# A change to a kernel

A Trainium2 kernel in raw Bass. Each change is traced through the code before it is run; then its result is given, and at the end why.

## The inputs

The reference program's inputs, by name, type and shape:

~~~text
L0_attn_a_x: float32 [2, 1024, 128]
L0_attn_a_w_qkv: float32 [384, 128]
L0_attn_a_w_proj: float32 [128, 128]
L0_attn_a_b_proj: float32 [128]
L0_attn_a_lambda_q1: float32 [4]
L0_attn_a_lambda_k1: float32 [4]
L0_attn_a_lambda_q2: float32 [4]
L0_attn_a_lambda_k2: float32 [4]
L0_attn_a_sub_norm_w: float32 [8]
L0_attn_b_Wq: float32 [128, 128]
L0_attn_b_Wk: float32 [128, 128]
L0_attn_b_Wv: float32 [128, 128]
L0_attn_b_Wo: float32 [128, 128]
L0_attn_b_bo: float32 [128]
L0_ffn_centroids: float32 [64, 128]
L0_ffn_expert_biases: float32 [64]
L0_ffn_Ws_up: float32 [128, 64]
L0_ffn_Ws_down: float32 [64, 128]
L0_ffn_W_up: float32 [64, 128, 64]
L0_ffn_W_down: float32 [64, 64, 128]
~~~

## The kernel

This version passes the check below. Parts that the changes do not touch are left out, as marked.

~~~python
from contextlib import ExitStack
import numpy as np
import concourse.bass as bass
from concourse import mybir
F32 = mybir.dt.float32
F32R = mybir.dt.float32r
BF16 = mybir.dt.bfloat16
ALU = mybir.AluOpType
ACT = mybir.ActivationFunctionType
AX_X = mybir.AxisListType.X
P = 128
BATCH, SEQ, DIM = 2, 1024, 128
NT = BATCH * SEQ // P
TB = SEQ // P
TOK = BATCH * SEQ
BANK = 512
NCH = TOK // BANK
SHIFTS = 4 * BANK // P
LN_EPS = 1e-5
HEADS_A = 16
HD_A = DIM // HEADS_A // 2
SUBS = 2 * HEADS_A
R = 4
GPB = SUBS // R
NG = BATCH * GPB
VD = 2 * HD_A
SCALE_A = HD_A ** -0.5
LAMBDA_INIT = 0.8 - 0.6 * float(np.exp(-0.3 * 0))
EPS_A = 1e-5
Q_SLOTS = (0, 0, 0, 1, 2, 1)
K_SLOTS = (2, 1, 0, 0, 0, 1)
SHIFT_ROW = HD_A * len(Q_SLOTS)
STRIP = 32
STACK_WRITES = 16 * 2 * (len(Q_SLOTS) + 1)
MAX_LOADS = 16 * 2 * R
QPG = 2 * TB
NQ = NG * QPG
LEAD = 12
BODY = 2 * QPG
HEAD_Q = 4
PRING = 4
SCORE_ORDER = (1, 3, 0, 2)
def max_tile(a):
    half, j = a // (2 * TB), a // 2 % TB
    return 2 * (j // 4) + a % 2, 4 * half + j % 4
HEADS_B = 16
HD_B = DIM // HEADS_B
SCALE_B = float(1.0 / np.sqrt(HD_B))
S0 = HEADS_B
S1 = SEQ // S0
E, F, TOPK = 64, 64, 8
PAIRS = E // 2
FULL = PAIRS // 2
WIDES = FULL + 1
LAG = 3
HPLACES = LAG + 1
ZSLOTS = 2
GSLOTS = 3
def max_pass_items():
    index = {}
    for g in range(-LEAD, NQ):
        for key in quad_items(g):
            index[key] = len(index)
    return index
def quad_items(g):
    items = []
    if 0 <= g + LEAD < NQ:
        items.append(("max", g + LEAD, 0))
    if (g + 3) % TB == 0 and 0 <= (g + 3) // TB < 2 * NG:
        items.append(("shift", (g + 3) // TB))
    if 0 <= g + LEAD < NQ:
        items.append(("max", g + LEAD, 1))
    return items
ITEM = max_pass_items()
def output_at(g):
    return (g - 10) // TB if g >= 10 and (g - 10) % TB == 0 and (g - 10) // TB < 2 * NG else None
def score_tiles():
    tiles = {}
    for g in range(NQ + 4):
        for p in range(R):
            if g < NQ:
                tiles["score", g, p] = len(tiles)
            if p == 1 and output_at(g) is not None:
                tiles["out", output_at(g)] = len(tiles)
    return tiles
TILE = score_tiles()
def ring_order(names):
    return {n: i for i, n in enumerate(names)}
A_ITEM = ring_order(["wT"] + [("xT", c) for c in range(NCH)] + [("va", c) for c in range(NCH)] + ["centT"])
D_ITEM = ring_order([("qk", j, c) for c in range(NCH) for j in range(2)])
SIDE = {
    NQ - 12: [("heads_T", 0)], NQ - 11: [("proj", 0), ("stats", ("f", 0))], NQ - 10: [("norm", ("f", 0))],
    NQ - 8: [("x_T", ("f", 0))], NQ - 7: [("affinity", 0)], NQ - 6: [("top", 0)], NQ - 5: [("sum", 0)], NQ - 4: [("gate_T", 0)],
    (0, 1): [("heads_T", 1)], (0, 3): [("proj", 1), ("stats", ("f", 1))], (0, 5): [("norm", ("f", 1))],
    (0, 7): [("x_T", ("f", 1))], (0, 8): [("affinity", 1)], (0, 10): [("top", 1)], (0, 12): [("sum", 1)],
    (0, 14): [("gate_T", 1), ("heads", 1)],
    (1, 2): [("heads_T", 2)], (1, 4): [("proj", 2), ("stats", ("f", 2))], (1, 5): [("y_T", 0), ("stats", ("b", 0))],
    (1, 6): [("norm", ("f", 2))], (1, 7): [("norm", ("b", 0))], (1, 8): [("x_T", ("f", 2))], (1, 9): [("affinity", 2)],
    (1, 10): [("heads_T", 3), ("x_T", ("b", 0))], (1, 11): [("top", 2)], (1, 12): [("proj", 3), ("stats", ("f", 3))],
    (1, 13): [("sum", 2)], (1, 14): [("norm", ("f", 3))], (1, 15): [("gate_T", 2)], (1, 16): [("x_T", ("f", 3))],
    (2, 0): [("affinity", 3)], (2, 2): [("top", 3)], (2, 4): [("sum", 3)], (2, 6): [("gate_T", 3)],
    (4, 1): [("top", 5)], (4, 3): [("sum", 5)], (4, 5): [("gate_T", 5)],
    (6, 1): [("top", 7)], (6, 3): [("sum", 7)], (6, 5): [("gate_T", 7)], (6, 7): [("y_T", 5)],
    (7, 5): [("y_T", 6)],
    (8, 0): [("y_T", 7)],
}
def also(where, *items):
    SIDE[where] = SIDE.get(where, []) + list(items)
for n, b in ((2, 0), (4, 1)):
    c, f = 2 * b + 1, 2 * b + NCH
    also((n, 4), ("y_T", n - 1), ("stats", ("b", c)))
    also((n, 6), ("norm", ("b", c)))
# ... lines 113 to 140 left out
def full_before(g):
    n, w = divmod(g, WIDES)
    return n * FULL + min(w, FULL)
def is_full(g):
    return g % WIDES < FULL
DVE_SIDE = ("proj", "stats", "norm", "y_T", "out_b", "top", "sum")
POOL_SIDE = ("stats", "x_T", "affinity", "top", "sum", "heads")
POOL_BUSY = 6
def works(where, stages):
    return any(st[0] in stages for st in SIDE.get(where, ()))
def low_on_pool(g):
    n, w = divmod(g + 1, WIDES)
    return g >= POOL_BUSY and (works((n, w), DVE_SIDE) and not works((n, w), POOL_SIDE) or not works((n, w), POOL_SIDE) and w % 3 == 0)
def lows_before(g, pool):
    return sum(low_on_pool(k) == pool for k in range(g))
SIDE_STEPS = sorted([k for k in SIDE if isinstance(k, int)]) + sorted([k for k in SIDE if not isinstance(k, int)])
BY_DVE = ("proj", "y_T", "out_b", "gram", "gram_k", "q_k", "energy", "mix_T", "v_mix")
BY_ACT = ("heads_T", "x_T", "affinity", "gate_T", "v_all")
SIDE_ITEMS = [(st, not isinstance(k, int)) for k in SIDE_STEPS for st in SIDE[k] if st[0] in BY_DVE + BY_ACT]
SIDE_ITEM = ring_order([st for st, _ in SIDE_ITEMS])
TAIL_ITEMS = sum(not late for _, late in SIDE_ITEMS)
FREED_DVE = ring_order([st for st, _ in SIDE_ITEMS if st[0] in BY_DVE])
FREED_ACT = ring_order([st for st, _ in SIDE_ITEMS if st[0] in BY_ACT])
SIDE_ORDER = [st for st, _ in SIDE_ITEMS]
LN = ring_order([("a", c) for c in range(NCH)] + [st[1] for k in SIDE_STEPS for st in SIDE[k] if st[0] == "stats"])
def score_banks():
    wide, bank = TILE["score", NQ - LEAD + 1, 0], []
    for n in range(len(TILE)):
        bank.append(4 + n % 3 if n < wide else 3 if n == wide else bank[n - 4])
    before = [max((m for m in range(max(0, n - 8), n) if bank[m] == bank[n]), default=None) for n in range(len(TILE))]
    return bank, before
SCORE_BANK, TILE_BEFORE = score_banks()
TAIL_BANK, SIDE_BANKS = 1, (5, 6, 7)
DOWN_BANK = 4
def side_bank(item):
    n = SIDE_ITEM[item]
    return TAIL_BANK if n < TAIL_ITEMS else SIDE_BANKS[n % 3]
def bank_before(item):
    n = SIDE_ITEM[item]
    return SIDE_ORDER[n - 1] if 0 < n <= TAIL_ITEMS else SIDE_ORDER[n - 3] if n >= TAIL_ITEMS + 3 else None
def chunk_of(key):
    return key[1] % NCH
def hybrid_layer(nc, x, w_qkv, w_proj, b_proj, lam_q1, lam_k1, lam_q2, lam_k2, sub_w,
                 w_q, w_k, w_v, w_o, b_o, cent, e_bias, ws_up, ws_down, w_up, w_down, out):
    ctx = ExitStack()
    with ctx:
        used = {}
        def sb(name, shape, dt=F32, where=ctx):
            used[where] = used.get(where, 0) + int(np.prod(shape[1:])) * (2 if dt == BF16 else 4)
            return where.enter_context(nc.sbuf_tensor(name, shape, dt))
        def sem(name):
            return ctx.enter_context(nc.semaphore(name))
        X = sb("X", [P, NT, DIM])
        XC = sb("XC", [P, NT, DIM])
        SQ = sb("SQ", [P, NT, DIM])
        XT = sb("XT", [P, TOK])
        raw = ExitStack()
        RAWU = sb("RAWU", [P, E * F], where=raw); RAWD = sb("RAWD", [P, PAIRS * DIM], where=raw)
        RAWSU = sb("RAWSU", [P, P], where=raw); RAWSD = sb("RAWSD", [P, DIM], where=raw)
        raw.close()
        WUL = sb("WUL", [P, E * F], F32R); WDL = sb("WDL", [P, PAIRS * DIM], F32R)
        WSUL = sb("WSUL", [P, P], F32R); WSDL = sb("WSDL", [P, DIM], F32R)
        WUH = sb("WUH", [P, E * F], F32R); WDH = sb("WDH", [P, PAIRS * DIM], F32R)
        WSUH = sb("WSUH", [P, P], F32R); WSDH = sb("WSDH", [P, DIM], F32R)
        ident = sb("ident", [P, P]); identb = sb("identb", [P, P], BF16)
        WT = sb("WT", [P, 4, DIM])
        CT = sb("CT", [P, E]); WVT = sb("WVT", [P, DIM])
        T8 = sb("T8", [P, HD_B]); H16 = sb("H16", [P, HEADS_B])
        BLK = sb("BLK", [P, DIM])
        WB = sb("WB", [P, 4, DIM])
        BPROJ = sb("BPROJ", [P, DIM]); BO = sb("BO", [P, DIM]); EBIAS = sb("EBIAS", [P, E])
        SUBW = sb("SUBW", [P, 2, VD])
        LAM = sb("LAM", [P, 4, HD_A]); lam_p = sb("lam_p", [P, 2, HD_A]); lam_s = sb("lam_s", [P, 2])
# ... lines 214 to 216 left out
        POWER = sb("POWER", [P, 1]); MINUS = sb("MINUS", [P, 1])
        top8 = sb("top8", [P, 4, TOPK]); wsum = sb("wsum", [P, 4]); wrec = sb("wrec", [P, 4])
        lam_e = sb("lam_e", [P, 2]); neg_lam = sb("neg_lam", [P, 1])
        VALL = XC[:].rearrange("p t c -> p (t c)").rearrange("p (g t v) -> p g t v", g=NG, t=TB)
        O = XT[:].rearrange("p (g t v) -> p g t v", g=NG, t=TB)
        kept = used[ctx]
        prep = ExitStack()
        PARTS = sb("PARTS", [P, 3, 2, TOK], BF16, where=prep)
        R1 = SQ[:, 0:2 * BANK // DIM, :].rearrange("p t c -> p (t c)").rearrange("p (j n) -> p j n", j=2)
        WQKV = sb("WQKV", [P, 3, DIM], where=prep); WPRJ = sb("WPRJ", [P, DIM], where=prep); CENT = sb("CENT", [E, DIM], where=prep)
        ZEROS = sb("ZEROS", [P, SEQ], BF16, where=prep); ONES = sb("ONES", [P, SEQ], BF16, where=prep)
        prep.close()
        attn = ExitStack()
        PR = sb("PR", [P, PRING, R, BANK], where=attn)
        KB = sb("KB", [P, 2, SEQ], BF16, where=attn)
        QB = sb("QB", [P, 2, SEQ], BF16, where=attn)
        VG = sb("VG", [P, 2, TB, 2, STRIP], where=attn)
        OTS = sb("OTS", [P, 2, BANK], where=attn)
        SHP = sb("SHP", [P, 2, 3 * SHIFTS], BF16, where=attn)
        SHT = sb("SHT", [3 * SHIFTS, 2, P], BF16, where=attn)
        ZERO = sb("ZERO", [P, SHIFTS], where=attn)
        QA = sb("QA", [P, 2, R // 2, SEQ], BF16, where=attn)
        KA = sb("KA", [P, 2, R // 2, BANK], BF16, where=attn)
        NEGMAX = sb("NEGMAX", [P, 2, SHIFTS], where=attn); SHR = sb("SHR", [P, SHIFTS], where=attn)
        OSB = sb("OSB", [P, 2, 4 * R, VD + 1], where=attn)
        ORC = sb("ORC", [P, 4 * R], where=attn); ORT = sb("ORT", [P, 4 * R], where=attn); TM = sb("TM", [P, 4 * R, VD], where=attn)
        attn.close()
        HF = sb("HF", [P, HPLACES, 2, BANK])
        HH = sb("HH", [P, HPLACES, 2, BANK], F32R); HL = sb("HL", [P, HPLACES, 2, BANK], F32R)
        YS = sb("YS", [P, BANK])
        GRAM = sb("GRAM", [P, BATCH, DIM]); GK = sb("GK", [P, BATCH, DIM])
        QK = sb("QK", [P, DIM]); QKR = sb("QKR", [P, HEADS_B])
        EN = sb("EN", [P, HEADS_B]); en_m = sb("en_m", [P, 1]); en_s = sb("en_s", [P, 1]); en_r = sb("en_r", [P, 1])
        MIXT = sb("MIXT", [P, DIM]); MIX = sb("MIX", [P, DIM]); VMIX = sb("VMIX", [P, BATCH, DIM])
        VP = sb("VP", [P, S0, S1]); RT = sb("RT", [P, SEQ])
# ... lines 252 to 254 left out
        XH = sb("XH", [P, TOK], F32R); XL = sb("XL", [P, TOK], F32R)
        CWT = sb("CWT", [E, 2, BANK]); GATE = sb("GATE", [P, GSLOTS, 2, BANK])
        assert used[ctx] <= 207 * 1024, used[ctx]
        CH = SQ[:, TB:TB + 4, 0:E]
        AFF, BI, EX, BR = (SQ[:, j:j + 2, :].rearrange("p t c -> p (t c)").rearrange("p (t e) -> p t e", e=E)
                           for j in (TB + 4, TB + 6, 0, 2))
        PS = ctx.enter_context(nc.psum_tensor("PS", [P, 8, BANK], F32))
        q_stack = nc.dram_tensor("q_stack", (NG, R, STRIP, SEQ), BF16, kind="Internal").ap()
        k_stack = nc.dram_tensor("k_stack", (NG, R, STRIP, SEQ), BF16, kind="Internal").ap()
        gate_d = nc.dram_tensor("gate_d", (2 * NCH, E, BANK), F32, kind="Internal").ap()
        mixed_d = nc.dram_tensor("mixed_d", (BATCH, S0, HD_B, HEADS_B, S1), F32, kind="Internal").ap()
        shift_d = nc.dram_tensor("shift_d", (2, 3, R, BANK), BF16, kind="Internal").ap()
# ... lines 267 to 279 left out
        kb_ld = [sem(f"kb_ld{u}") for u in range(2)]
        m_full, m_free, s_full, p_ready = (sem(n) for n in ("m_full", "m_free", "s_full", "p_ready"))
        av_done, o_evac, o_done, v_cp = (sem(n) for n in ("av_done", "o_evac", "o_done", "v_cp"))
        o_step = sem("o_step")
# ... lines 284 to 300 left out
        def evacuated(item):
            if item in FREED_DVE:
                return side_dve, FREED_DVE[item] + 1
            return side_act, FREED_ACT[item] + 1
        block = ctx.enter_context(nc.Block())
        @block.sync
        def _(sp):
# ... lines 308 to 317 left out
            def fill_shift_rows(b):
                for stack, fill in ((q_stack, ZEROS), (k_stack, ONES)):
                    rows = stack[b * GPB:(b + 1) * GPB, :, SHIFT_ROW:STRIP, :].rearrange("g r s n -> (g r) (s n)")
                    sp.dma_start(rows, fill[:].unsqueeze(1).to_broadcast([P, 2, SEQ])).then_inc(st_w[b], 16)
            def write_parts(b, part):
                for j, (stack, slots) in enumerate(((q_stack, Q_SLOTS), (k_stack, K_SLOTS))):
                    src = PARTS[:, part, j, b * SEQ:(b + 1) * SEQ]
                    places = [c for c, a in enumerate(slots) if a == part]
                    for c in places:
                        rows = stack[b * GPB:(b + 1) * GPB, :, HD_A * c:HD_A * (c + 1), :].rearrange("g r d n -> (g r) d n")
                        sp.dma_start(rows, src).then_inc(st_w[b], 16)
            def write_stacks(b):
                n = 2 * (NCH // BATCH) * (b + 1)
                for part, made in enumerate((qk_hi, qk_mid, qk_lo)):
                    sp.wait_ge(made, n)
                    write_parts(b, part)
# ... lines 334 to 342 left out
            def load_strips(stack, tile, u, g, there):
                sp.dma_start(tile[:, u, :], stack[g].rearrange("r s n -> (r s) n")).then_inc(there, 16)
            def load_max(u, g, keys=True):
                for rp in range(R // 2):
                    for h in range(2):
                        strips = slice(2 * STRIP * h, 2 * STRIP * (h + 1))
                        sp.dma_start(QA[strips, u, rp, :],
                                     q_stack[g, 2 * rp:2 * rp + 2].rearrange("r s n -> (r s) n")).then_inc(qa_ld[u], 16)
                        if not keys:
                            continue
                        sp.dma_start(KA[strips, u, rp, :],
                                     k_stack[g, 2 * rp:2 * rp + 2, :, h * BANK:(h + 1) * BANK].rearrange("r s n -> (r s) n")
                                     ).then_inc(qa_ld[u], 16)
# ... lines 356 to 365 left out
            def shift_rows(s, half):
                u, hs = s % 2, 2 * s + half
                sp.wait_ge(m_free, ITEM["shift", hs] + 1)
                sp.dma_start(shift_d[half].rearrange("a r (t n) -> (a r t) n", n=P), SHT[:, half, :]).then_inc(sh_w, 16)
                sp.wait_ge(sh_w, 48 * s + 16 * (half + 2))
                for r in range(R):
                    lo = STRIP * r + SHIFT_ROW
                    sp.dma_start(QB[lo:lo + 3, u, half * BANK:(half + 1) * BANK], shift_d[half, :, r, :]).then_inc(sh_r, 16)
            def group_loads(s, more):
                u = s % 2
                if s >= 2:
                    sp.wait_ge(s_full, TILE["score", QPG * (s - 1) - 1, R - 1] + 1)
                if s:
                    load_strips(q_stack, QB, u, s, sh_w)
                    load_strips(k_stack, KB, u, s, kb_ld[u])
                for half in range(2):
                    shift_rows(s, half)
                if more:
                    sp.wait_ge(m_full, ITEM["max", QPG * s + QPG - 1, 1] + 1)
                    load_max(u, s + 2)
            for s in range(NG):
                group_loads(s, s < NG - 2)
            rows_out = out.rearrange("b (n p) c -> p (b n) c", p=P)
            def mix_out(b):
                sp.wait_ge(*evacuated(("v_all", 2 * b + 1)))
                sp.dma_start(mixed_d[b].rearrange("i d a j -> (d a) i j"), VP[:]).then_inc(mix_w[b], 16)
            def mix_back(b):
                sp.wait_ge(mix_w[b], 16)
                if b:
                    sp.wait_ge(*evacuated(("out_b", 1)))
                sp.dma_start(RT[:], mixed_d[b].rearrange("i d a j -> (i d) (a j)")).then_inc(mix_r[b], 16)
            def store(c):
                sp.wait_ge(*evacuated(("y_T", NCH + c)))
                sp.dma_start(rows_out[:, 4 * c:4 * c + 4, :], X[:, 4 * c:4 * c + 4, :]).then_inc(stored, 16)
            def write_gates(n):
                sp.wait_ge(*evacuated(("gate_T", n)))
                sp.dma_start(gate_d[n], CWT[:, n % 2, :]).then_inc(gate_w, 16)
            write_gates(0)
            for n in range(2 * NCH):
                sp.wait_ge(gate_w, 16 * (n + 1))
                gates = gate_d[n].rearrange("(w u h) t -> w h u t", u=2, h=2)
                for w in range(FULL):
# ... lines 408 to 415 left out
                    if (n, w) in ((3, 3), (5, 3)):
                        mix_back((n - 3) // 2)
                    if n > NCH and w == 9:
                        store(n - NCH - 1)
                if n < 2 * NCH - 1:
# ... lines 421 to 424 left out
        def _(pool):
            nsteps = [0]
            def link(ins):
                nsteps[0] += 1
                ins.then_inc(pool_step, 1)
                pool.wait_ge(pool_step, nsteps[0])
# ... lines 431 to 441 left out
            def newton(r, t, v, done):
                link(nc.gpsimd.tensor_tensor(t, r, r, op=ALU.mult))
                link(nc.gpsimd.tensor_tensor(t, t, v, op=ALU.mult))
                link(nc.gpsimd.tensor_scalar(t, t, -0.5, 1.5, ALU.mult, ALU.add))
                nc.gpsimd.tensor_tensor(r, r, t, op=ALU.mult).then_inc(done, 1)
            def root_inverse(r, t, v, done):
                link(nc.gpsimd.tensor_tensor(r, v, POWER[:].to_broadcast(list(v.shape)), op=ALU.pow))
                newton(r, t, v, done)
            def root_of(key):
                n = LN[key]
                pool.wait_ge(ln_var, n + 1)
                root_inverse(ln_inv[:, n % 2, :], ln_tmp[:, n % 2, :], ln_ve[:, n % 2, :], ln_r_ok)
            for c in range(NCH):
                root_of(("a", c))
            def low_weights(n, dst, src, hi):
                pool.wait_ge(w_hi, n + 1)
                nc.gpsimd.tensor_tensor(dst[:], src[:], hi[:].bitcast(F32), op=ALU.subtract).then_inc(w_lo, 1)
            def values(u, g):
                pool.wait_ge(a_free, A_ITEM["va", NCH - 1] + 1)
                nc.gpsimd.tensor_copy(
                    VG[:, u, :, :, 0:VD],
                    VALL[:, bass.ds(g, 1), :, :].rearrange("p o t (h d) -> p (o t) h d", d=VD)).then_inc(v_cp, 1)
            def shift_parts(hs):
                pool.wait_ge(m_free, ITEM["max", TB * hs + TB - 1, 1] + 1)
                u, w = hs % 2, SHIFTS
                nc.gpsimd.tensor_tensor(SHP[:, u, 0:w], NEGMAX[:, u, :], ZERO[:], op=ALU.add).then_inc(sh_split, 1)
                pool.wait_ge(sh_split, (4 * hs + 1))
                nc.gpsimd.tensor_tensor(SHR[:], NEGMAX[:, u, :], SHP[:, u, 0:w], op=ALU.subtract).then_inc(sh_split, 1)
                pool.wait_ge(sh_split, (4 * hs + 2))
                nc.gpsimd.tensor_tensor(SHP[:, u, w:2 * w], SHR[:], ZERO[:], op=ALU.add).then_inc(sh_split, 1)
                pool.wait_ge(sh_split, (4 * hs + 3))
                nc.gpsimd.tensor_tensor(SHP[:, u, 2 * w:3 * w], SHR[:], SHP[:, u, w:2 * w], op=ALU.subtract).then_inc(sh_split, 1)
                pool.wait_ge(sh_split, (4 * hs + 4))
# ... lines 475 to 525 left out
            def heads(b):
                pool.wait_ge(v_cp, NG)
                nc.gpsimd.tensor_tensor(
                    XC[:, b * TB:(b + 1) * TB, :].rearrange("p t (g v) -> p t g v", v=2 * VD),
                    O[:, b * GPB:(b + 1) * GPB, :, :].rearrange("p g t v -> p t g v"),
                    SUBW[:].rearrange("p j v -> p (j v)").unsqueeze(1).unsqueeze(1).to_broadcast([P, TB, GPB, 2 * VD]),
                    op=ALU.mult).then_inc(heads_ok, 1)
            for hs in range(1, 2 * NG):
                shift_parts(hs)
                if hs >= 2:
                    output(hs - 2)
                if hs % 2 == 0 and hs < 2 * NG - 2:
                    pool.wait_ge(av_done, TB * hs)
                    values((hs // 2 + 1) % 2, hs // 2 + 1)
                if 2 <= hs < 2 * NG - 1:
                    heads_norm(hs - 2)
                if hs == 2 * NG - 3:
                    heads(0)
            def side(where):
                for stage, arg in SIDE.get(where, ()):
                    if stage == "heads":
                        heads(arg)
                    elif stage == "x_T" and arg[0] == "f":
                        cols = slice(chunk_of(arg) * BANK, (chunk_of(arg) + 1) * BANK)
                        pool.wait_ge(xh_ok, arg[1] + 1)
# ... lines 551 to 567 left out
            def low(g):
                pool.wait_ge(hh_ok, g + 1)
                if g >= HPLACES:
                    pool.wait_ge(down_ok, g - HPLACES + 1)
                k, u = g % HPLACES, 2 if is_full(g) else 1
                nc.gpsimd.tensor_tensor(HL[:, k, 0:u, :], HF[:, k, 0:u, :], HH[:, k, 0:u, :].bitcast(F32),
                                        op=ALU.subtract).then_inc(hl_pool, 1)
            for where in range(NQ - BODY + HEAD_Q, NQ):
                side(where)
                if where == NQ - 11:
                    heads_norm(2 * NG - 3)
            for k in (2 * NG - 2, 2 * NG - 1):
                output(k)
                heads_norm(k)
            for g in range(2 * NCH * WIDES):
                n, w = divmod(g, WIDES)
                side((n, w))
                if g and low_on_pool(g - 1):
                    low(g - 1)
            if low_on_pool(2 * NCH * WIDES - 1):
                low(2 * NCH * WIDES - 1)
        @block.scalar
        def _(act):
            def evac(key, dst, src):
                n = A_ITEM[key]
                act.wait_ge(a_full, n + 1)
                nc.scalar.activation(dst, src(n % 4), ACT.Copy).then_inc(a_free, 1)
# ... lines 595 to 597 left out
            def load_up(part):
                es = slice(part * E // 4, (part + 1) * E // 4)
                act.dma_start(RAWU[:].rearrange("d (e f) -> d e f", f=F)[:, es, :],
                              w_up[es, :, :].rearrange("e d f -> d e f")).then_inc(ld_up, 16)
            def high_and_middle(c):
                cols = slice(c * BANK, (c + 1) * BANK)
                for j in range(2):
                    n = D_ITEM["qk", j, c]
                    act.wait_ge(d_full, n + 1)
                    nc.scalar.activation(PARTS[:, 0, j, cols], PS[:, 4 + n % 4, :], ACT.Copy).then_inc(qk_hi, 1)
                for j in range(2):
                    n = D_ITEM["qk", j, c]
                    act.wait_ge(qk_r1, n + 1)
                    nc.scalar.activation(PARTS[:, 1, j, cols], R1[:, n % 2, :], ACT.Copy).then_inc(qk_mid, 1)
# ... lines 612 to 625 left out
            for rp in range(R // 2):
                for h in range(2):
                    act.dma_start(KA[2 * STRIP * h:2 * STRIP * (h + 1), 0, rp, :],
                                  k_stack[0, 2 * rp:2 * rp + 2, :, h * BANK:(h + 1) * BANK].rearrange("r s n -> (r s) n")
                                  ).then_inc(qa_ld[0], 16)
# ... lines 631 to 642 left out
            def exp_quad(s):
                if s >= PRING:
                    act.wait_ge(av_done, s - (PRING - 1))
                for p, r in enumerate(SCORE_ORDER):
                    n = TILE["score", s, p]
                    act.wait_ge(s_full, n + 1)
                    nc.scalar.activation(PR[:, s % PRING, r, :], PS[:, SCORE_BANK[n], :], ACT.Exp, scale=SCALE_A).then_inc(p_ready, 1)
                    if p == 0 and s >= 9 and (s - 9) % TB == 0:
                        evac_out(s)
                    if p == 1 and output_at(s) is not None:
                        copy_out(output_at(s))
            def evac_out(s):
                k = (s - 9) // TB
                act.wait_ge(av_done, s - 1)
                if k >= 2:
                    act.wait_ge(s_full, TILE["out", k - 2] + 1)
                nc.scalar.activation(OTS[:, k % 2, :], PS[:, 7, :], ACT.Copy).then_inc(o_evac, 1)
            def copy_out(k):
                n = TILE["out", k]
                act.wait_ge(s_full, n + 1)
                if k >= 2:
                    act.wait_ge(o_done, k - 1)
                nc.scalar.activation(OSB[:, k % 2, :, :], PS[:, SCORE_BANK[n], :].rearrange("p (m v) -> p m v", v=STRIP)[:, :, 0:VD + 1],
                                     ACT.Copy).then_inc(p_ready, 1)
            def side_evac(item, dst, src, func=ACT.Copy):
                act.wait_ge(side_full, SIDE_ITEM[item] + 1)
                nc.scalar.activation(dst, src, func).then_inc(side_act, 1)
            def side(where):
                for item in SIDE.get(where, ()):
                    stage, arg = item
                    bank = side_bank(item) if item in SIDE_ITEM else None
                    if stage == "heads_T":
                        side_evac(item, XT[:, arg * BANK:(arg + 1) * BANK], PS[:, bank, :])
                    elif stage == "x_T":
# ... lines 677 to 680 left out
                        if arg[0] == "b":
                            nc.scalar.activation(XT[:, cols], PS[:, bank, :], ACT.Copy).then_inc(side_act, 1)
                        else:
                            nc.scalar.activation(XT[:, cols], PS[:, bank, :], ACT.Copy)
                            nc.scalar.activation(XH[:, cols], PS[:, bank, :], ACT.Copy).then_inc(xh_ok, 1)
                            act.wait_ge(xh_ok, arg[1] + 1)
                            act.sem_inc(side_act, 1)
                    elif stage == "affinity":
                        side_evac(item, AFF, PS[:, bank, 0:4 * E].rearrange("p (t e) -> p t e", e=E))
                        act.wait_ge(*evacuated(item))
                        if isinstance(where, int):
                            nc.scalar.activation(EX, AFF, ACT.Exp, scale=-1.0).then_inc(ex_ok, 1)
                        else:
                            nc.scalar.activation(EX, AFF, ACT.Sigmoid).then_inc(ex_ok, 1)
                    elif stage == "gate_T":
# ... lines 696 to 707 left out
            def high(g):
                if g >= HPLACES:
                    act.wait_ge(down_ok, g - HPLACES + 1)
                if is_full(g):
                    act.wait_ge(hf_ok, full_before(g) + 1)
                else:
                    act.wait_ge(silu_ok, g + 1)
                k, u = g % HPLACES, 2 if is_full(g) else 1
                nc.scalar.activation(HH[:, k, 0:u, :], HF[:, k, 0:u, :], ACT.Copy).then_inc(hh_ok, 1)
            def silu(g):
                act.wait_ge(z_full, g + 1)
                z = 2 * (g % ZSLOTS)
                if is_full(g):
                    nc.scalar.activation(PS[:, z:z + 2, :], PS[:, z:z + 2, :], ACT.Silu).then_inc(silu_ok, 1)
                    return
                if g >= HPLACES:
                    act.wait_ge(hh_ok, g - HPLACES + 1)
                    act.wait_ge(hl_ok, lows_before(g - HPLACES + 1, False))
                    act.wait_ge(hl_pool, lows_before(g - HPLACES + 1, True))
                nc.scalar.activation(HF[:, g % HPLACES, 0, :], PS[:, z, :], ACT.Silu).then_inc(silu_ok, 1)
            def chunk_sum(n):
                act.wait_ge(down_ok, (n + 1) * WIDES)
                nc.scalar.activation(YS[:], PS[:, DOWN_BANK, :], ACT.Copy).then_inc(y_evac, 1)
            for s in range(NQ):
                exp_quad(s)
                side(s)
            silu(0)
            evac_out(NQ + 1)
            silu(1)
            copy_out(2 * NG - 1)
            for g in range(2 * NCH * WIDES):
                n, w = divmod(g, WIDES)
                if n and w == LAG:
                    chunk_sum(n - 1)
                side((n, w))
# ... lines 743 to 750 left out
        def _(dve):
            nsteps = [0]
            def link(ins):
                nsteps[0] += 1
                ins.then_inc(dve_step, 1)
                dve.wait_ge(dve_step, nsteps[0])
            def stats(key):
                n, c = LN[key], chunk_of(key)
                for t in range(4):
                    last = nc.vector.bn_stats(ln_st[:, n % 2, t, :], X[:, 4 * c + t, :])
                link(last)
                for t in range(4):
                    last = nc.vector.bn_aggr(ln_mv[:, n % 2, t, :], ln_st[:, n % 2, t, :])
                link(last)
                nc.vector.tensor_scalar(ln_ve[:, n % 2, :], ln_mv[:, n % 2, :, 1], LN_EPS, None, ALU.add).then_inc(ln_var, 1)
            def norm(key):
                n, c = LN[key], chunk_of(key)
                dve.wait_ge(ln_r_ok, n + 1)
                for t in range(4):
                    last = nc.vector.tensor_scalar(XC[:, 4 * c + t, :], X[:, 4 * c + t, :], ln_mv[:, n % 2, t, 0:1],
                                                   ln_inv[:, n % 2, t:t + 1], ALU.subtract, ALU.mult)
                last.then_inc(ln_xn, 1)
            def rest_and_low(c):
                cols = slice(c * BANK, (c + 1) * BANK)
                for j in range(2):
                    n = D_ITEM["qk", j, c]
                    dve.wait_ge(qk_hi, n + 1)
                    nc.vector.tensor_tensor(R1[:, n % 2, :], PS[:, 4 + n % 4, :], PARTS[:, 0, j, cols], op=ALU.subtract).then_inc(qk_r1, 1)
                for j in range(2):
                    n = D_ITEM["qk", j, c]
                    dve.wait_ge(qk_r1, n + 1)
                    dve.wait_ge(qk_mid, n + 1)
                    nc.vector.tensor_tensor(PARTS[:, 2, j, cols], R1[:, n % 2, :], PARTS[:, 1, j, cols], op=ALU.subtract).then_inc(qk_lo, 1)
                dve.wait_ge(qk_lo, 2 * (c + 1))
# ... lines 785 to 800 left out
            nc.vector.tensor_copy(BLK[:].rearrange("p (a d) -> p a d", d=HD_B),
                                  H16[:].unsqueeze(2).to_broadcast([P, HEADS_B, HD_B])).then_inc(blk_ok, 1)
            def slot(it):
                return 2 * (it % 2)
            def max_quad(s):
                for key in quad_items(s):
                    it = ITEM[key]
                    e = slot(it)
                    dve.wait_ge(m_full, it + 1)
                    if key[0] == "max":
                        ga, a = key[1] // QPG, 2 * (key[1] % QPG) + key[2]
                        hs = 2 * ga + a // (2 * TB)
                        if a % (2 * TB) == 0 and hs >= 2:
                            dve.wait_ge(sh_split, 4 * (hs - 1))
                        r, nt = max_tile(a)
                        col = 4 * r + nt % 4
                        nc.vector.tensor_reduce(NEGMAX[:, hs % 2, col:col + 1], PS[:, e:e + 2, :].rearrange("p b n -> p (b n)"),
                                                axis=AX_X, op=ALU.max, negate=True).then_inc(m_free, 1)
                    else:
                        hs = key[1]
                        if hs >= 2:
                            dve.wait_ge(sh_w, 48 * (hs // 2 - 1) + 16 * (hs % 2 + 2))
                        nc.vector.tensor_copy(SHT[:, hs % 2, :], PS[0:3 * SHIFTS, e, 0:P // 2].bitcast(BF16)).then_inc(m_free, 1)
            for s in range(-LEAD, NQ - BODY + HEAD_Q):
                max_quad(s)
            def gated(g):
                h, k, z = full_before(g), g % HPLACES, 2 * (g % ZSLOTS)
                dve.wait_ge(silu_ok, g + 1)
                dve.wait_ge(gate_ld[h % GSLOTS], 32 * (h // GSLOTS + 1))
                if g >= HPLACES:
                    dve.wait_ge(hh_ok, g - HPLACES + 1)
                    dve.wait_ge(hl_ok, lows_before(g - HPLACES + 1, False))
                    dve.wait_ge(hl_pool, lows_before(g - HPLACES + 1, True))
                nc.vector.tensor_tensor(HF[:, k, :, :], PS[:, z:z + 2, :], GATE[:, h % GSLOTS, :, :], op=ALU.mult).then_inc(hf_ok, 1)
            def low(g):
                if g >= HPLACES:
                    dve.wait_ge(down_ok, g - HPLACES + 1)
                dve.wait_ge(hh_ok, g + 1)
                k, u = g % HPLACES, 2 if is_full(g) else 1
                nc.vector.tensor_tensor(HL[:, k, 0:u, :], HF[:, k, 0:u, :], HH[:, k, 0:u, :].bitcast(F32),
                                        op=ALU.subtract).then_inc(hl_ok, 1)
            def side(where):
                for item in SIDE.get(where, ()):
                    stage, arg = item
                    bank = side_bank(item) if item in SIDE_ITEM else None
                    if item in FREED_DVE:
                        dve.wait_ge(side_full, SIDE_ITEM[item] + 1)
                    if stage in ("proj", "out_b"):
                        tiles = X[:, 4 * arg:4 * arg + 4, :].rearrange("p t c -> p (t c)")
                        if stage == "proj":
                            dve.wait_ge(xb_ok, 1)
                        else:
                            dve.wait_ge(x_biased, arg + 1)
                        nc.vector.tensor_tensor(tiles, tiles, PS[:, bank, :], op=ALU.add).then_inc(side_dve, 1)
# ... lines 855 to 857 left out
                    elif stage == "stats":
                        c = chunk_of(arg)
                        before = {"f": ("proj", c) if arg[1] < NCH else ("out_b", c), "b": ("y_T", c)}[arg[0]]
                        dve.wait_ge(*evacuated(before))
                        stats(arg)
# ... lines 863 to 906 left out
                    elif stage == "v_mix":
                        nc.vector.tensor_copy(VMIX[:, arg, :].rearrange("p (d a) -> p a d", a=HEADS_B),
                                              PS[:, bank, 0:DIM].rearrange("p (a d) -> p a d", d=HD_B)).then_inc(side_dve, 1)
            for s in range(NQ - BODY + HEAD_Q, NQ):
                max_quad(s)
                side(s)
            for g in range(2 * NCH * WIDES):
                n, w = divmod(g, WIDES)
                side((n, w))
                if is_full(g):
                    gated(g)
                if g and not low_on_pool(g - 1):
                    low(g - 1)
            if not low_on_pool(2 * NCH * WIDES - 1):
                low(2 * NCH * WIDES - 1)
            side((2 * NCH, 0))
        @block.tensor
        def _(pe):
            mm = nc.tensor.matmul
            def ring(key, items, full, free, put):
                n = items[key]
                if n >= 4:
                    pe.wait_ge(free, n - 3)
                put((0 if items is A_ITEM else 4) + n % 4).then_inc(full, 1)
            def transposes(tiles):
                def put(n):
                    for j, t in enumerate(tiles):
                        last = nc.tensor.transpose(PS[:, n, j * P:j * P + t.shape[0]], t, ident[0:t.shape[0], 0:t.shape[0]])
                    return last
                return put
            pe.wait_ge(ident_ok, 1)
            pe.wait_ge(ld_w, 32)
            ring("wT", A_ITEM, a_full, a_free, transposes([WQKV[:, j, :] for j in range(3)] + [WPRJ[:]]))
            def chunk(w, c):
                return lambda n: mm(PS[:, n, :], w, XT[:, c * BANK:(c + 1) * BANK], start=True, stop=True)
            def tokens(src, w, c):
                def put(n):
                    for j in range(4):
                        t = 4 * c + j
                        last = mm(PS[:, n, j * P:(j + 1) * P], src[:, t * P:(t + 1) * P], w, start=True, stop=True)
                    return last
                return put
            def queries_and_keys(c):
                pe.wait_ge(a_free, A_ITEM["xT", c] + 1)
                for j in range(2):
                    ring(("qk", j, c), D_ITEM, d_full, qk_r1, chunk(WT[:, j, :], c))
            for c in range(NCH):
                pe.wait_ge(ln_xn, LN["a", c] + 1)
                ring(("xT", c), A_ITEM, a_full, a_free, transposes([XC[:, 4 * c + j, :] for j in range(4)]))
                if c:
                    queries_and_keys(c - 1)
            queries_and_keys(NCH - 1)
            for c in range(NCH):
                ring(("va", c), A_ITEM, a_full, a_free, tokens(XT, WT[:, 2, :], c))
            def centroids(n):
                nc.tensor.transpose(PS[:, n, 0:E], CENT[:], ident[0:E, 0:E])
                return nc.tensor.transpose(PS[:, n, E:E + DIM], WB[:, 2, :], ident[:])
            pe.wait_ge(ld_b, 16 * 5)
            ring("centT", A_ITEM, a_full, a_free, centroids)
            pe.wait_ge(qk_r1, 2 * NCH)
            pe.wait_ge(a_free, A_ITEM["centT"] + 1)
            pe.wait_ge(identb_ok, 1)
            def m_items(which):
                for key in which:
                    it = ITEM[key]
                    e = 2 * (it % 2)
                    if it >= 2:
                        pe.wait_ge(m_free, it - 1)
                    if key[0] == "max":
                        ga, a = key[1] // QPG, 2 * (key[1] % QPG) + key[2]
                        (r, nt), u = max_tile(a), ga % 2
                        if a == 0:
                            pe.wait_ge(qa_ld[u], MAX_LOADS * (ga // 2 + 1))
                        for h in range(2):
                            lo = 2 * STRIP * h + STRIP * (r % 2)
                            last = mm(PS[:, e + h, :], QA[lo:lo + STRIP, u, r // 2, nt * P:(nt + 1) * P],
                                      KA[lo:lo + STRIP, u, r // 2, :], start=True, stop=True)
                    else:
                        hs = key[1]
                        pe.wait_ge(sh_split, 4 * (hs + 1))
                        last = nc.tensor.transpose(PS[0:3 * SHIFTS, e, 0:P // 2].bitcast(BF16), SHP[:, hs % 2, :], identb[:])
                    last.then_inc(m_full, 1)
            def bank_free(n):
                before = TILE_BEFORE[n]
                if before is not None:
                    pe.wait_ge(p_ready, before + 1)
                elif SCORE_BANK[n] == 3:
                    pe.wait_ge(m_free, ITEM["max", NQ - 1, 1] + 1)
            def scores(s, p):
                n, q = TILE["score", s, p], s % QPG
                half, mt, u = q // TB, q % TB, s // QPG % 2
                if q == 0 and p == 0:
                    grp = s // QPG
                    pe.wait_ge(kb_ld[u], 16 * (grp // 2 + 1))
                if q % TB == 0 and p == 0:
                    pe.wait_ge(sh_r, 64 * (s // TB + 1))
                bank_free(n)
                r = SCORE_ORDER[p]
                strip = slice(STRIP * r, STRIP * (r + 1))
                mm(PS[:, SCORE_BANK[n], :], KB[strip, u, mt * P:(mt + 1) * P],
                   QB[strip, u, half * BANK:(half + 1) * BANK], start=True, stop=True).then_inc(s_full, 1)
            def out_tile(k):
                n = TILE["out", k]
                bank_free(n)
                pe.wait_ge(o_evac, k + 1)
                for j in range(4):
                    last = nc.tensor.transpose(PS[:, SCORE_BANK[n], j * P:(j + 1) * P], OTS[:, k % 2, j * P:(j + 1) * P], ident[:])
                last.then_inc(s_full, 1)
            def weighted_values(s, h):
                q = s % QPG
                mt, u = q % TB, s // QPG % 2
                if mt == 0 and h == 0:
                    return
                if h == 0 or mt == 0:
                    pe.wait_ge(p_ready, TILE["score", s, R - 1] + 1)
                if q == 0:
                    pe.wait_ge(v_cp, s // QPG + 1)
                if mt == 0 and s:
                    pe.wait_ge(o_evac, s // TB)
                cols = slice(h * BANK // 2, (h + 1) * BANK // 2) if mt else slice(0, BANK)
                for r in range(R):
                    last = mm(PS[STRIP * r:STRIP * (r + 1), 7, cols], VG[:, u, mt, r // 2, :], PR[:, s % PRING, r, cols],
                              start=mt == 0, stop=mt == TB - 1 and h == 1)
                if h:
                    last.then_inc(av_done, 1)
            def quad(s):
                items = quad_items(s)
                scored, valued = s >= 0, s >= 1
                if scored:
                    scores(s, 0)
                m_items(items[:1])
                if scored:
                    scores(s, 1)
                if output_at(s) is not None:
                    out_tile(output_at(s))
                if valued:
                    weighted_values(s - 1, 0)
                if scored:
                    scores(s, 2)
                m_items(items[1:2])
                if scored:
                    scores(s, 3)
                if s >= NQ - BODY + HEAD_Q:
                    side(s)
                if valued:
                    weighted_values(s - 1, 1)
                m_items(items[2:])
            def side(where):
                for item in SIDE.get(where, ()):
                    stage, arg = item
                    bank = side_bank(item) if item in SIDE_ITEM else None
                    if item not in SIDE_ITEM:
                        continue
                    before = bank_before(item)
                    if before is not None:
                        pe.wait_ge(*evacuated(before))
                    elif SIDE_ITEM[item] == 0:
                        pe.wait_ge(m_free, ITEM["max", NQ - 1, 1] + 1)
                    if stage == "heads_T":
                        pe.wait_ge(heads_ok, arg // 2 + 1)
                        last = transposes([XC[:, 4 * arg + j, :] for j in range(4)])(bank)
                    elif stage == "proj":
                        pe.wait_ge(*evacuated(("heads_T", arg)))
                        last = tokens(XT, WT[:, 3, :], arg)(bank)
                    elif stage == "x_T":
                        c = chunk_of(arg)
                        pe.wait_ge(ln_xn, LN[arg] + 1)
                        last = transposes([XC[:, 4 * c + j, :] for j in range(4)])(bank)
                    elif stage == "affinity":
                        pe.wait_ge(*evacuated(("x_T", ("f", arg))))
                        for j in range(4):
                            t = 4 * (arg % NCH) + j
                            last = mm(PS[:, bank, j * E:(j + 1) * E], XT[:, t * P:(t + 1) * P], CT[:], start=True, stop=True)
                    elif stage == "gate_T":
                        pe.wait_ge(ch_ok, arg + 1)
                        for j in range(4):
                            last = nc.tensor.transpose(PS[0:E, bank, j * P:(j + 1) * P], CH[:, j, :], ident[:])
                    elif stage == "y_T":
                        pe.wait_ge(y_evac, arg + 1)
                        last = transposes([YS[:, j * P:(j + 1) * P] for j in range(4)])(bank)
                    elif stage == "gram":
                        for j in range(TB):
                            t = XC[:, arg * TB + j, :]
                            last = mm(PS[:, bank, 0:DIM], t, t, start=j == 0, stop=j == TB - 1)
                    elif stage == "gram_k":
                        pe.wait_ge(*evacuated(("gram", arg)))
                        last = mm(PS[:, bank, 0:DIM], GRAM[:, arg, :], WB[:, 1, :], start=True, stop=True)
                    elif stage == "q_k":
                        pe.wait_ge(*evacuated(("gram_k", arg)))
                        last = mm(PS[:, bank, 0:DIM], WB[:, 0, :], GK[:, arg, :], start=True, stop=True)
                    elif stage == "energy":
                        pe.wait_ge(blk_ok, 1)
                        pe.wait_ge(*evacuated(("q_k", arg)))
                        last = mm(PS[:, bank, 0:HEADS_B], BLK[:], QKR[:], start=True, stop=True)
                    elif stage == "mix_T":
                        pe.wait_ge(mix_in, arg + 1)
                        last = nc.tensor.transpose(PS[:, bank, 0:DIM], MIXT[:], ident[:])
                    elif stage == "v_mix":
                        pe.wait_ge(*evacuated(("mix_T", arg)))
                        last = mm(PS[:, bank, 0:DIM], WVT[:], MIX[:], start=True, stop=True)
                    elif stage == "v_all":
                        pe.wait_ge(*evacuated(("v_mix", arg // 2)))
                        pe.wait_ge(*evacuated(("x_T", ("b", arg))))
                        last = chunk(VMIX[:, arg // 2, :], arg)(bank)
                    elif stage == "out_b":
                        pe.wait_ge(mix_r[arg // 2], 16)
                        last = tokens(RT, WB[:, 3, :], arg % 2)(bank)
                    last.then_inc(side_full, 1)
            def split3(dst, ah, al, bh, bl, first, last):
                mm(dst, ah, bh, start=first, stop=False)
                mm(dst, ah, bl, start=False, stop=False)
                return mm(dst, al, bh, start=False, stop=last)
            def up(g):
                n, w = divmod(g, WIDES)
                cols = slice(n % NCH * BANK, (n % NCH + 1) * BANK)
                if g >= ZSLOTS:
                    before = g - ZSLOTS
                    if is_full(before):
                        pe.wait_ge(hf_ok, full_before(before) + 1)
                    else:
                        pe.wait_ge(silu_ok, before + 1)
                for u in range(2 if w < FULL else 1):
                    j = 2 * w + u
                    wh, wl = (WUH[:, j * P:(j + 1) * P], WUL[:, j * P:(j + 1) * P]) if w < FULL else (WSUH[:], WSUL[:])
                    last = split3(PS[:, 2 * (g % ZSLOTS) + u, :], wh, wl, XH[:, cols], XL[:, cols], True, True)
                last.then_inc(z_full, 1)
            def down(g):
                n, w = divmod(g, WIDES)
                k = g % HPLACES
                if w == 0 and n:
                    pe.wait_ge(y_evac, n)
                pe.wait_ge(hh_ok, g + 1)
                if low_on_pool(g):
                    pe.wait_ge(hl_pool, lows_before(g + 1, True))
                else:
                    pe.wait_ge(hl_ok, lows_before(g + 1, False))
                for u in range(2 if w < FULL else 1):
                    j = 2 * w + u
                    wh, wl = (WDH[:, j * DIM:(j + 1) * DIM], WDL[:, j * DIM:(j + 1) * DIM]) if w < FULL else (WSDH[:], WSDL[:])
                    last = split3(PS[:, DOWN_BANK, :], wh, wl, HH[:, k, u, :], HL[:, k, u, :], j == 0, w == FULL)
                last.then_inc(down_ok, 1)
            for s in range(-LEAD, NQ):
                quad(s)
            pe.wait_ge(w_lo, 4)
# ... lines 1151 to 1153 left out
            for h in range(2):
                weighted_values(NQ - 1, h)
            up(1)
            out_tile(2 * NG - 1)
            for g in range(2 * NCH * WIDES):
                n, w = divmod(g, WIDES)
                if g == 1:
                    pe.wait_ge(p_ready, len(TILE))
                side((n, w))
                if w == 0 and n:
                    pe.wait_ge(xl_ok, n + 1)
                if g > 1:
# ... lines 1166 to 1171 left out
_INS = ["L0_attn_a_x", "L0_attn_a_w_qkv", "L0_attn_a_w_proj", "L0_attn_a_b_proj", "L0_attn_a_lambda_q1",
# ... lines 1173 to 1175 left out
_OUTS = [((BATCH, SEQ, DIM), "float32")]
def kernel(**inputs):
# ... lines 1178 to 1183 left out
    for name in _INS:
        a = _np.ascontiguousarray(inputs[name])
        arrays[f"in_{name}_dram"] = a
        args.append(nc.dram_tensor(f"in_{name}_dram", a.shape, _mybir.dt.from_np(a.dtype), kind="ExternalInput").ap())
    for i, (shape, dtype) in enumerate(_OUTS):
        dt = _mybir.dt.from_np(_np.dtype(dtype))
        args.append(nc.dram_tensor(f"out_{i}_dram", shape, dt, kind="ExternalOutput").ap())
    hybrid_layer(nc, *args)
    r = _run(nc, [arrays], core_ids=[0])
    return r.results[0]["out_0_dram"]
~~~

## The check

Each version is built for the chip and then run in the instruction-level simulator with its race detector on. The run must end, and the outputs must be finite and agree with the reference within bounds. A version can fail by a data race, a semaphore race, a deadlock, NaN or inf, wrong values, a read of memory that it has not written, or a refusal by the build. The simulator fills memory that was never written with NaN and refuses most reads of bytes that still belong to an earlier tile.

## Change 1, to the kernel above

~~~diff
--- before.py
+++ after.py
@@ -39,6 +39,7 @@
 BODY = 2 * QPG
 HEAD_Q = 4
 PRING = 4
+HEAD_TWICE = 6
 SCORE_ORDER = (1, 3, 0, 2)
 def max_tile(a):
     half, j = a // (2 * TB), a // 2 % TB
@@ -977,10 +978,11 @@
                         (r, nt), u = max_tile(a), ga % 2
                         if a == 0:
                             pe.wait_ge(qa_ld[u], MAX_LOADS * (ga // 2 + 1))
-                        for h in range(2):
-                            lo = 2 * STRIP * h + STRIP * (r % 2)
-                            last = mm(PS[:, e + h, :], QA[lo:lo + STRIP, u, r // 2, nt * P:(nt + 1) * P],
-                                      KA[lo:lo + STRIP, u, r // 2, :], start=True, stop=True)
+                        for _ in range(2 if HEAD_TWICE <= it < 2 * LEAD + 2 else 1):
+                            for h in range(2):
+                                lo = 2 * STRIP * h + STRIP * (r % 2)
+                                last = mm(PS[:, e + h, :], QA[lo:lo + STRIP, u, r // 2, nt * P:(nt + 1) * P],
+                                          KA[lo:lo + STRIP, u, r // 2, :], start=True, stop=True)
                     else:
                         hs = key[1]
                         pe.wait_ge(sh_split, 4 * (hs + 1))
@@ -1029,12 +1031,22 @@
                               start=mt == 0, stop=mt == TB - 1 and h == 1)
                 if h:
                     last.then_inc(av_done, 1)
+            def keep_busy(s):
+                if s < NQ - LEAD + 2:
+                    return
+                if s == NQ - LEAD + 2:
+                    pe.wait_ge(m_free, len(ITEM))
+                for h in range(2):
+                    lo = 2 * STRIP * h
+                    mm(PS[:, 2 * h, :], QA[lo:lo + STRIP, (NG - 1) % 2, 0, 0:P], KA[lo:lo + STRIP, (NG - 1) % 2, 0, :],
+                       start=True, stop=True)
             def quad(s):
                 items = quad_items(s)
                 scored, valued = s >= 0, s >= 1
                 if scored:
                     scores(s, 0)
                 m_items(items[:1])
+                keep_busy(s)
                 if scored:
                     scores(s, 1)
                 if output_at(s) is not None:
~~~

### Trace

1. The diff, hunk by hunk.
- Hunk 1 adds the constant `HEAD_TWICE = 6`.
- Hunk 2, in `m_items`, issues the pair of max matmuls twice for items 6 ≤ `it` < 26. It writes banks `e` and `e + 1`, reads `QA` and `KA`, and leaves `m_full` on `last`.
- Hunk 3 adds `keep_busy(s)`: two matmuls into banks 0 and 2 from `QA` and `KA` slot `(NG - 1) % 2`, one wait on `m_free`, and no increment. `quad` calls it after `m_items(items[:1])`.

2. Constants. HD_A = 4, SUBS = 32, GPB = 8, NG = 16, TB = 8, QPG = 16, NQ = 256, LEAD = 12. `keep_busy` acts for s ≥ 246, up to 255. There are 512 max items and 32 shift items, so len(ITEM) = 544.

3. Hunk 2, values. Each matmul has `start=True, stop=True` and writes a whole bank on 128 partitions, so the repeat overwrites with the same result. `last` is the final matmul, and `m_full` still rises once per item. The counts that the DVE waits on are unchanged.

4. Hunk 2, tile positions. `lo` is 64h + 32(r % 2), so h = 0 and h = 1 are different row tiles, writing different banks. The repeat writes bank e + h from the same `lo`, so each bank sees one row tile within an item. The Trainium skill (TensorE: Matmul & The Clock Gate) states that matmuls start and end in program order, so the single increment covers all four. The earlier DVE read is closed by `pe.wait_ge(m_free, it - 1)`, which stands before the loop.

5. The `m_free` wait: can 544 be reached? The last items are:
- Quad 243: ("max", 255, 0) is 541 and ("max", 255, 1) is 542.
- Quad 244: empty, since 247 % 8 = 7.
- Quad 245: ("shift", 31) is 543, since 248 // 8 = 31.

The PE issues item 543 in quad 245, before the wait in quad 246. The pool's `shift_parts(31)` needs `m_free` ≥ ITEM["max", 255, 1] + 1 = 543. The DVE copy needs `sh_w` ≥ 48·14 + 48 = 720, from group 14. Before `max_quad(245)` the DVE runs `side(244)` (`heads_T`, an ACT item), and `side(245)` comes after it. Nothing here needs a PE instruction from quad 246 or later, so no cycle forms. At 544 the DVE has finished every read of banks 0–3 in the max pass.

6. Operands. `QA[lo:lo+32, 1, 0, 0:128]` and `KA[lo:lo+32, 1, 0, :]` are bf16, with K = 32, M = 128 and N = 512, starting at partitions 0 and 64. The output is one fp32 bank, which is legal. Slot 1 was last loaded for group 15 by `load_max(u, s + 2)` at s = 13. The PE already waited `qa_ld[1]` ≥ 128·8 at ga = 15, a = 0. No load follows, because `more` is false for s ≥ 14. The bytes are written and ordered before these reads.

7. Banks in quads 246–255. Does anything else use bank 0 or bank 2?
- Score tiles use banks 4–6 below `wide` = TILE["score", 245, 0]. From there they use bank 3 and then `bank[n - 4]`, a rotation over banks 3–6.
- Weighted values use bank 7, and tail side items use `TAIL_BANK` = 1.
- Shift 31 has e = 2·(543 % 2) = 2, and its read is covered by the 544 wait.

Within `keep_busy`, bank 0 always comes from row tile 0 and bank 2 from row tile 64. The transpose into bank 2 finished before the DVE read it, so no other access is live there.

8. Later writers of banks 0 and 2. `up(0)` writes banks 0 and 1. Its call is presumably in the left-out lines 1151–1153, which are not judged. `up(1)` writes banks 2 and 3. Both start with `first` True and follow on the same engine in program order, so nothing stale is added. They are K = 128 matmuls into banks last written by 32-row tiles. Between the last `keep_busy(255)` and them lie `scores(255, 1..3)` and `weighted_values(254, ·)`, which are full-K matmuls that complete in order. `silu(0)` reads after `z_full`, which is attached to a later matmul.

9. SBUF lifetime. `attn.close()` frees the attention tiles, and `HF`, `HH`, `HL`, `YS`, … `XH`, `XL`, `CWT`, `GATE` are allocated afterwards from the same base. `QA` and `KA` were last read at quad 243 and are now read until quad 255. Does a tail item write those bytes?

Attention offsets per partition, taking allocation in order:

| Tile | Start | End |
|---|---|---|
| PR | 0 | 32768 |
| KB | 32768 | 36864 |
| QB | 36864 | 40960 |
| VG | 40960 | 45056 |
| OTS | 45056 | 49152 |
| SHP | 49152 | 49248 |
| SHT | 49248 | 49760 |
| ZERO | 49760 | 49824 |
| QA | 49824 | 58016 |
| KA | 58016 | 62112 |
| NEGMAX, SHR | 62112 | 62304 |
| OSB | 62304 | 63456 |
| ORC, ORT, TM | 63456 | 64096 |

10. Successor offsets from the same base:
- HF, HH and HL take 16384 each and end at 49152.
- YS ends at 51200, GRAM at 52224, GK at 53248 and QK at 53760.
- QKR, EN and the en_* tiles end near 53900, MIXT and MIX near 54924, and VMIX near 55948.
- VP ends near 60044 and RT near 64140.
- `XH` starts at or beyond about 64140, past TM's end at 64096. Lines 252–254 can only add tiles before it, or hold an assertion.

The bytes read by `keep_busy` are QA slot 1 (53920–54176) and KA slot 1 (60064–61088). These fall under MIXT and RT, give or take padding.

11. Who writes those successors, and when? The tail items are heads_T, proj, stats, norm, x_T, affinity, top, sum and gate_T. In the printed lines they write XT, X, XC, XH, the SQ views and `ln_st`, `ln_mv`, `ln_ve`, `ln_inv` and `ln_tmp`. XL, CWT and GATE also lie past RT.
- MIXT is consumed after `mix_in` by the stage `mix_T`.
- RT is loaded by `mix_back` at (n, w) = (3, 3) and (5, 3), behind `v_all`.
- YS is written by `chunk_sum` after `down_ok` ≥ 17.
- VP, GRAM and the other tiles of the side stages follow `side_full` of late items; HF, HH and HL follow `z_full`.

All of these depend on PE increments issued after quad 255. Those increments complete after the `keep_busy` matmuls by in-order completion. The writers of MIXT and the schedule lines 113–140 are left out and not guessed.

12. Neighbours. The new wait delays `scores(246, 1)` until shift 31 is copied. The SP needs that same copy for `shift_rows(15, 1)`, and `scores(248, 0)` waits for it anyway through `sh_r` ≥ 64·32. Does the pool reach `shift_parts(31)` without later PE work? It first runs `output(28)` and `heads_norm(28)`, whose tile sits at output_at(234), and it has already had to do so for quad 245. The stall ends.

13. Weighing. The repeats are idempotent, no semaphore count changes, and the one new wait can be met. The riskiest new accesses are the write of bank 2 against the DVE's copy of shift 31, closed by `pe.wait_ge(m_free, len(ITEM))`, and the extended read of `QA` and `KA`, whose successors are written only in the expert phase. The extra matmuls carry no increment, and their ordering rests on later PE increments. A residual risk is a race report from a left-out writer over those bytes. The forecast is a pass.

Verdict before the run: it passes the check (chance of passing: 85 in 100).

### Result

The version passed the check. It also gave the right result on a Trainium2 chip.

## Why change 1 passed

A near version failed with a data race:

~~~text
PsumBankConflict: PSUM bank conflict (core 0): PE WRITE(PS) and the earlier PE WRITE(PS) both use PSUM bank 0, partitions 0-31, and nothing orders them: the earlier instruction is PE instruction #4090 and engine PE is only synchronized with PE instructions through #4080. PSUM collision: two Tensor Engine matmuls from different row tiles (stationary operands at SBUF partitions 0 and 32, tiling mode 32x128) write the same PSUM bank quadrant (partitions 0-127 and 0-127) without ordering. The PE array runs different row tiles of one tiling mode concurrently; on trn2 this is NRT error 1004 (PSUM_COLLISION) at 4 or more fp32 columns per matmul and silently wrong sums at 1-2 columns.
[cut]
~~~

From that version to this one:

~~~diff
--- before.py
+++ after.py
@@ -1032,11 +1032,11 @@
                 if h:
                     last.then_inc(av_done, 1)
-            def keep_busy(s, parity):
+            def keep_busy(s):
                 if s < NQ - LEAD + 2:
                     return
-                if s == NQ - LEAD + 2 and not parity:
+                if s == NQ - LEAD + 2:
                     pe.wait_ge(m_free, len(ITEM))
                 for h in range(2):
-                    lo = 2 * STRIP * h + STRIP * parity
+                    lo = 2 * STRIP * h
                     mm(PS[:, 2 * h, :], QA[lo:lo + STRIP, (NG - 1) % 2, 0, 0:P], KA[lo:lo + STRIP, (NG - 1) % 2, 0, :],
                        start=True, stop=True)
@@ -1047,5 +1047,5 @@
                     scores(s, 0)
                 m_items(items[:1])
-                keep_busy(s, 0)
+                keep_busy(s)
                 if scored:
                     scores(s, 1)
@@ -1057,5 +1057,4 @@
                     scores(s, 2)
                 m_items(items[1:2])
-                keep_busy(s, 1)
                 if scored:
                     scores(s, 3)
~~~

The weak place is `keep_busy`: its matmuls write banks 0 and 2 quad after quad with no increment and no PE wait on each other. It holds because of `lo = 2 * STRIP * h` with output `PS[:, 2 * h, :]`: bank 0 is always written from partition 0 and bank 2 from partition 64, so each bank sees one row tile there.

The near version had `lo = 2 * STRIP * h + STRIP * parity` and a second call `keep_busy(s, 1)`. For h = 0, bank 0 was written from partition 0, then from partition 32 in the same quad. The message names exactly that: bank 0, stationary operands at partitions 0 and 32, tiling mode 32x128, with #4090 unordered. That pair is likely those two calls.

The rule comes from the message and from the Trainium skill (PSUM — Partial Sum Buffer), which agree: different row tiles of one tiling mode may not write one bank and quadrant unsynchronised; program order is not enough.

The max items also change row tile on one bank through `STRIP * (r % 2)`, but `pe.wait_ge(m_free, it - 1)` orders them. `pe.wait_ge(m_free, len(ITEM))`, 544, orders the first `keep_busy` matmuls after the last max items and the shift 31 copy.

The trace in hindsight. Step 7 decided it: "bank 0 always comes from row tile 0 and bank 2 from row tile 64". Step 8 is false in calling `scores(255, 1..3)` "full-K matmuls": they use `strip = slice(STRIP * r, STRIP * (r + 1))`, so K = 32; only `weighted_values` has K = 128. Step 9 is false on `SHP`: `[P, 2, 3 * SHIFTS]` in bf16 is 2·48·2 = 192 bytes, not 96, so every later row of its table is 96 too low and TM ends at 64192. Step 10 is therefore false in putting 64140 past TM's end, and the bytes that `keep_busy` reads are 54016–54272 and 60160–61184, which by its count of the successors still lie under MIXT and RT. Step 8 guessed the place of `up(0)`; steps 10 and 11 rested on allocation order and left-out writers; steps 5 and 12 on the partly unprinted `side` and `output`. The pass settles these for the check: no report on `up` over banks 0 and 2, nor on the longer life of `QA` and `KA`.

To carry over. When matmuls with K = 32 are added or repeated without a semaphore, list for each PSUM bank the start partition of every operand strip that writes it; a change of strip on one bank and quadrant, in one tiling mode, needs a wait or an explicit drain between the two writes.
